# A change to a kernel

A Trainium2 kernel in raw Bass. Each change is traced through the code before it is run; then its result is given, and at the end why.

## The inputs

The reference program's inputs, by name, type and shape:

~~~text
x: float32 [32, 256, 320]
ctx_2048: float32 [32, 120, 512]
fside_S_0: float32 [256]
L0_xattn_W_q: float32 [320, 320]
L0_xattn_W_k: float32 [512, 320]
L0_xattn_W_v: float32 [512, 320]
L0_xattn_W_k_ip: float32 [512, 320]
L0_xattn_W_v_ip: float32 [512, 320]
L0_xattn_W_out: float32 [320, 320]
L0_xattn_b_out: float32 [320]
~~~

## The kernel

This version passes the check below. Parts that the changes do not touch are left out, as marked.

~~~python
import concourse.bass as bass
from concourse import mybir
from contextlib import ExitStack
B, S, C = 32, 256, 320
T_ALL, E = 120, 512
N_IP = 4
T = T_ALL - N_IP
H = 20
DH = C // H
SCALE = DH ** -0.5
SEM_SCALE = 0.5
EPS = 1e-12
P = 128
QB = S // P
KC, KE = 3, E // P
ROWS = [P, P, C - 2 * P]
PAIRS = H // 2
QUAD = 2 * DH
HU = 4
UNITS = H // HU * QB
ALL = B * UNITS
ZW = N_IP + 2 + DH
BLK = ZW + T + ZW
YW = ZW + T
CP = KC * P
KQ = 4
Q01, K_ROWS, K_TRANSPOSED, Q2 = range(KQ)
BACK = 5
PARTS = 3
COPIES = PARTS * P // QUAD
NORM_HEADS = ((0, 12), (12, H))
NORMS = len(NORM_HEADS)
def cross_attention(nc, x, xt01, xt2, ctxt, ipt, mask, wq, wk, wv, wki, wvi, wo, bo,
                    ident_c, headmask_c, ipmask_c, out):
    f32, f32r = mybir.dt.float32, mybir.dt.float32r
    ALU = mybir.AluOpType
    ACT = mybir.ActivationFunctionType
    AX = mybir.AxisListType.X
    ctx = ExitStack()
    with ctx:
        def sb(name, shape, dt=f32):
            return ctx.enter_context(nc.sbuf_tensor(name, shape, dt))
        def ps(name, shape):
            return ctx.enter_context(nc.psum_tensor(name, shape, f32))
        def sem(name):
            return ctx.enter_context(nc.semaphore(name))
        Wq = sb("Wq", [P, KC, CP])
        Wqhi, Wqlo = sb("Wqhi", [P, KC, CP], f32r), sb("Wqlo", [P, KC, CP], f32r)
        Wohi, Wolo = sb("Wohi", [P, KC, C], f32r), sb("Wolo", [P, KC, C], f32r)
        Wkhi, Wklo = sb("Wkhi", [P, KE, C], f32r), sb("Wklo", [P, KE, C], f32r)
        vchi, vclo = sb("vchi", [P, KE, C + P], f32r), sb("vclo", [P, KE, C + P], f32r)
        chi, clo = vchi[:, :, C:C + P], vclo[:, :, C:C + P]
        ident, ones = sb("ident", [P, P]), sb("ones", [P, P])
        headmask = sb("headmask", [P, 2])
        ipmask = sb("ipmask", [H * N_IP, C])
        smask = sb("smask", [P, QB])
        expo = sb("expo", [P, 1])
        ipinv = sb("ipinv", [P, B * N_IP])
        ipnorm = sb("ipnorm", [P, 1])
        kipT = sb("kipT", [P, KC, B * N_IP])
        kiphi = sb("kiphi", [P, KC, B * N_IP], f32r)
        kiplo = sb("kiplo", [P, KC, B * N_IP], f32r)
        kdiphi = sb("kdiphi", [P, KC, 2, B * N_IP], f32r)
        kdiplo = sb("kdiplo", [P, KC, 2, B * N_IP], f32r)
# ... lines 65 to 71 left out
        qhi = [sb(f"qhi{i}", [P, KC, S], f32r) for i in range(2)]
        qlo = [sb(f"qlo{i}", [P, KC, S], f32r) for i in range(2)]
# ... lines 74 to 76 left out
        kdhi, kdlo = sb("kdhi", [P, KC, 2, T_ALL], f32r), sb("kdlo", [P, KC, 2, T_ALL], f32r)
        qs = [sb(f"qs{i}", [P, PAIRS, S], f32r) for i in range(2)]
        ks = [sb(f"ks{i}", [P, PAIRS, 2 * T_ALL], f32r) for i in range(2)]
# ... lines 80 to 96 left out
        on = [on_both[:, i] for i in range(2)]
# ... lines 98 to 101 left out
        def early(buffer, k, n):
            flat = buffer[:].rearrange("p a b -> p (a b)" if len(buffer.shape) == 3 else
                                       "p a b c -> p (a b c)")
            return flat[:, 0:k * n].rearrange("p (k n) -> p k n", k=k)
# ... lines 106 to 113 left out
        vip_dram = nc.dram_tensor("vip_scratch", (B, N_IP, C), f32, kind="Internal").ap()
        wq_in, wk_in, ip_in, wvo_in = sem("wq_in"), sem("wk_in"), sem("ip_in"), sem("wvo_in")
        consts_in, vip_out = sem("consts_in"), sem("vip_out")
# ... lines 117 to 119 left out
        qs_in = [sem(f"qs_in{i}") for i in range(2)]
        ks_in = [sem(f"ks_in{i}") for i in range(2)]
        stored = [sem(f"stored{i}") for i in range(2)]
        w_high, w_split, stacks_cleared = sem("w_high"), sem("w_split"), sem("stacks_cleared")
        ip_power, ip_diag, ip_spread_mm = sem("ip_power"), sem("ip_diag"), sem("ip_spread_mm")
        preset, expo_set, ip_squared = sem("preset"), sem("expo_set"), sem("ip_squared")
        ip_norm_mm, ip_k_mm, ip_v_mm = sem("ip_norm_mm"), sem("ip_k_mm"), sem("ip_v_mm")
        kip_split, kdip_ready = sem("kip_split"), sem("kdip_ready")
        ip_floor, ip_inv, kip_ready, vip_ready = (sem("ip_floor"), sem("ip_inv"), sem("kip_ready"),
                                                  sem("vip_ready"))
        scores_mm, max_done, exp_done = sem("scores_mm"), sem("max_done"), sem("exp_done")
# ... lines 131 to 135 left out
        k_low, kd_ready, vbd_ready = sem("k_low"), sem("kd_ready"), sem("vbd_ready")
        q_low, g_spread = sem("q_low"), sem("g_spread")
        split_hi, x_split, context_split, oT_done = (sem("split_hi"), sem("x_split"),
                                                     sem("context_split"), sem("oT_done"))
# ... lines 140 to 147 left out
        N_CONSTS = 16 * 4
        def wait(eng, s, n):
            if not isinstance(n, int) or n > 0:
                eng.wait_ge(s, n)
        def is_unit(b, u):
            return not isinstance(b, int) or 0 <= UNITS * b + u < ALL
        def is_batch(b):
            return not isinstance(b, int) or 0 <= b < B
        def every_batch(eng, batch):
            for b in range(-2, B + 2):
                batch(b, b % 2, b // 2)
        def parts_in(s, pair):
            return s, 16 * COPIES * (pair + 1)
        def slot(u):
            u %= UNITS
            return slice(u % QB * H + u // QB * HU, u % QB * H + u // QB * HU + HU)
        def some_heads(t, part):
            h0, h1 = NORM_HEADS[part]
            pattern = "p (q h) z -> p q h z" if len(t.shape) == 3 else "p (q h) -> p q h"
            return t[:].rearrange(pattern, q=QB)[:, :, h0:h1]
        @block.sync
        def _(sp):
            def load_wq():
                sp.dma_start(Wq[:, 0:2, 0:C], wq[0:2 * P, :].rearrange("(k p) n -> p k n", p=P)).then_inc(
                    wq_in, 16)
                for half in range(2):
                    sp.dma_start(Wq[ROWS[2] * half:ROWS[2] * (half + 1), 2, 0:C], wq[2 * P:C, :]).then_inc(
                        wq_in, 16)
            def load_other_weights():
                for dst, src, s in ((Wk, wk, wk_in), (ipT, ipt, ip_in), (Wki, wki, ip_in), (Wvi, wvi, ip_in),
                                    (Wv, wv, wvo_in)):
                    src = src if dst is ipT else src.rearrange("(k p) n -> p k n", p=P)
                    sp.dma_start(dst[:], src).then_inc(s, 16)
                sp.dma_start(Wo[:, 0:2, :], wo[0:2 * P, :].rearrange("(k p) n -> p k n", p=P)).then_inc(
                    wvo_in, 16)
                sp.dma_start(Wo[0:ROWS[2], 2, :], wo[2 * P:C, :]).then_inc(wvo_in, 16)
                sp.dma_start(Wo[ROWS[2]:ROWS[2] + 1, 2, :], bo).then_inc(wvo_in, 16)
            def load_batch(b, par):
                sp.dma_start(xT[par][:, 0:2, :], xt01[b]).then_inc(batch_in[par], 16)
                for half in range(2):
                    sp.dma_start(xT[par][ROWS[2] * half:ROWS[2] * (half + 1), 2, :], xt2[b]).then_inc(
                        batch_in[par], 16)
                sp.dma_start(cT[par][:], ctxt[b]).then_inc(batch_in[par], 16)
            def copy_parts(stack, hi, lo, parts, s):
                for r in range(P // QUAD):
                    n = len(range(r, PAIRS, P // QUAD))
                    for i, part in enumerate(parts):
                        src = (hi, lo)[part][QUAD * r:QUAD * (r + 1), 0:n]
                        if len(src.shape) == 4:
                            src = src.rearrange("p m e t -> p m (e t)")
                        sp.dma_start(stack[QUAD * i:QUAD * (i + 1), r:PAIRS:P // QUAD, :].bitcast(f32),
                                     src.bitcast(f32)).then_inc(s, 16)
            load_wq()
            load_batch(0, 0)
            load_other_weights()
            def batch(b, par, pair):
                if is_batch(b + 3):
                    wait(sp, context_split, b + 2)
                    load_batch(b + 3, 1 - par)
                if isinstance(b, int) and b == -1:
                    sp.wait_ge(vip_ready, 1)
                    sp.dma_start(vip_dram.rearrange("b n c -> (b n) c"), vip[:]).then_inc(vip_out, 16)
                    sp.wait_ge(vip_out, 16)
                if is_batch(b):
                    wait(sp, vbd_ready, b - 1)
                    sp.dma_start(viprep[par][:], vip_dram[b].unsqueeze(0).broadcast_to(
                        [H, N_IP, C])).then_inc(vip_in[par], 16)
                    wait(sp, back_free, BACK * (b - 1))
                    sp.dma_start(xn[par][:], x[b].rearrange("(q p) c -> p q c", p=P)).then_inc(
                        xn_in[par], 16)
                if is_batch(b - 2):
                    wait(sp, back_free, BACK * (b - 1))
                    sp.dma_start(out[b - 2].rearrange("(q p) c -> p q c", p=P), y[par][:]).then_inc(
                        stored[par], 16)
                if is_batch(b + 2):
                    sp.wait_ge(kd_ready, b + 3)
                    copy_parts(ks[par], kdhi, kdlo, (0, 1, 0), ks_in[par])
                    sp.wait_ge(q_low, 2 * (b + 3))
                    copy_parts(qs[par], qhi[par], qlo[par], (0, 0, 1), qs_in[par])
            every_batch(sp, batch)
            for par in range(2):
                sp.wait_ge(stored[par], 16 * (B // 2))
        @block.tensor
        def _(pe):
            mm, tr = nc.tensor.matmul, nc.tensor.transpose
            pe.wait_ge(preset, 1)
            pe.wait_ge(w_split, 2)
            def image_prompt():
                pe.wait_ge(ip_in, 16 * 3)
                for m in range(KC):
                    for k in range(KE):
                        last = mm(yP[0][0:ROWS[m], 0, m * P:(m + 1) * P], Wki[:, k, m * P:m * P + ROWS[m]],
                                  ipT[:, k, :], start=k == 0, stop=k == KE - 1)
                last.then_inc(ip_k_mm, 1)
                pe.wait_ge(ip_squared, 1)
                for k in range(KE):
                    last = mm(transP[:, 0:1], ipT2[:, k, :], ones[:, 0:1], start=k == 0, stop=k == KE - 1)
                last.then_inc(ip_norm_mm, 1)
                for k in range(KE):
                    last = mm(scoresP[0][:, 0:C], ipT[:, k, :], Wvi[:, k, :], start=k == 0, stop=k == KE - 1)
                last.then_inc(ip_v_mm, 1)
                pe.wait_ge(ip_diag, 1)
                mm(scoresP[1][:, 0:P], ones[:], diag[:, 0, :], start=True, stop=True).then_inc(ip_spread_mm, 1)
            def units_may_start():
                pe.wait_ge(kip_ready, 1)
                pe.wait_ge(vip_ready, 1)
                pe.wait_ge(ip_inv, 1)
                pe.wait_ge(w_split, 4)
            def products_of(dst, operands):
                for n, (stationary, moving) in enumerate(operands):
                    last = mm(dst, stationary, moving, start=n == 0, stop=n == len(operands) - 1)
                return last
            def kq(b, par, pair, piece):
                if not is_batch(b):
                    return
                if piece == Q01:
                    wait(pe, vg_free, b)
                wait(pe, kq_free, KQ * b + piece)
                if piece != K_TRANSPOSED:
                    pe.wait_ge(context_split if piece == K_ROWS else x_split, b + 1)
                if piece in (Q01, Q2):
                    for m in (0, 1) if piece == Q01 else (2,):
                        cols = slice(m * P, (m + 1) * P)
                        last = products_of(sharedP[:, m % 2 * S:m % 2 * S + S], [
                            (w[:, k, cols], x_[:, k, :]) for k in range(KC - 1)
                            for w, x_ in ((Wqhi, xhi), (Wqlo, xhi), (Wqhi, xlo))] + [
                            (Wqhi[:, KC - 1, cols], x_[:, KC - 1, :]) for x_ in (xhi, xlo)])
                elif piece == K_ROWS:
                    if isinstance(b, int) and b == 0:
                        pe.wait_ge(w_split, 3)
                    last = products_of(sharedP[:, 0:C], [
                        (c[:, k, :], w[:, k, :]) for k in range(KE)
                        for c, w in ((chi, Wkhi), (chi, Wklo), (clo, Wkhi))])
                else:
                    for m in range(KC):
                        last = tr(sharedP[0:ROWS[m], m * T:(m + 1) * T], k_rows[:, m * P:m * P + ROWS[m]],
                                  ident[0:T, 0:T])
                last.then_inc(kq_mm, 1)
            def vg(b, par, pair, piece):
                if not is_batch(b):
                    return
                if isinstance(b, int) and b < 3:
                    pe.wait_ge(kq_free, KQ * (b + 1))
                else:
                    pe.wait_ge(back_free, BACK * (b - 2))
                products_of(sharedP[:, 0:C + P], [
                    (c[:, k, :], w[:, k, :]) for k in range(KE)
                    for c, w in ((chi, vchi), (chi, vclo), (clo, vchi))]).then_inc(vg_mm, 1)
            def back(b, par, pair, piece):
                if not is_batch(b):
                    return
                if piece == 0:
                    if isinstance(b, int):
                        pe.wait_ge(vg_free, min(b + 3, B))
                        pe.wait_ge(kq_free, KQ * min(b + 4, B))
                    else:
                        pe.wait_ge(kq_free, KQ * (b + 4))
                    pe.wait_ge(pip_done, b + 1)
                wait(pe, back_free, BACK * b + piece)
# ... lines 307 to 330 left out
            def scores(b, par, pair, u):
                if not is_unit(b, u):
                    return
                g, q = u // QB, u % QB
                if u == 0:
                    pe.wait_ge(*parts_in(qs_in[par], pair))
                    pe.wait_ge(*parts_in(ks_in[par], pair))
                    if isinstance(b, int) and b == 0:
                        pe.wait_ge(stacks_cleared, 1)
                wait(pe, exp_done, UNITS * b + u - 1)
                for j in range(2):
                    last = mm(scoresP[u % 2][:, 2 * T_ALL * j:2 * T_ALL * (j + 1)],
                              qs[par][:, 2 * g + j, q * P:(q + 1) * P], ks[par][:, 2 * g + j, :],
                              start=True, stop=True)
                last.then_inc(scores_mm, 1)
            def transposes(b, par, u):
                if not is_unit(b, u):
                    return
                pe.wait_ge(exp_done, UNITS * b + u + 1)
                wait(pe, probT_ready, UNITS * b + u)
                for h in range(HU):
                    last = tr(transP[0:T, h * P:(h + 1) * P], prob[:, (2 * par + u) % 4, h, :], ident[:])
                last.then_inc(trans_mm, 1)
            def products(b, par, u):
                if not is_unit(b, u):
                    return
                if u == 0:
                    pe.wait_ge(g_spread, b + 1)
                pe.wait_ge(probT_ready, UNITS * b + u + 1)
                wait(pe, zlo_done, UNITS * b + u - 1)
                for h in range(HU):
                    r = h % 2
                    last = mm(yP[u % 2][:, h // 2, r * YW:(r + 1) * YW], probT[:, u % 2, h, :],
                              rhs[par][:, u // QB * 2 + h // 2, r * ZW:r * ZW + YW], start=True, stop=True)
                last.then_inc(y_mm, 1)
            SHARED = [(back, -2, 2), (back, -2, 3), (back, -2, 4), (vg, 1, 0), (kq, 2, Q01),
                      (kq, 2, K_ROWS), (kq, 2, K_TRANSPOSED), (kq, 2, Q2), (back, -1, 0), (back, -1, 1)]
            def batch(b, par, pair):
                for u in range(UNITS):
                    what, off, piece = SHARED[u]
                    what(b + off, (par + off) % 2, pair + (par + off) // 2, piece)
                    if u == 4 and isinstance(b, int) and b == -2:
                        image_prompt()
                    if u == 0 and isinstance(b, int) and b == -1:
                        units_may_start()
                    if u + 2 < UNITS:
                        scores(b, par, pair, u + 2)
                    else:
                        scores(b + 1, 1 - par, pair + par, u + 2 - UNITS)
                    transposes(b, par, u)
                    if u:
                        products(b, par, u - 1)
                    else:
                        products(b - 1, 1 - par, UNITS - 1)
            every_batch(pe, batch)
        @block.scalar
        def _(act):
            copy = nc.scalar.copy
            act.dma_start(ident[:], ident_c).then_inc(consts_in, 16)
            act.dma_start(headmask[:], headmask_c).then_inc(consts_in, 16)
            act.dma_start(ipmask[:], ipmask_c).then_inc(consts_in, 16)
            act.dma_start(smask[:], mask).then_inc(consts_in, 16)
            act.wait_ge(preset, 1)
            act.wait_ge(wq_in, 16 * 3)
            nc.scalar.mul(Wqhi[:], Wq[:], SCALE).then_inc(w_high, 1)
            def wk_high():
                act.wait_ge(wk_in, 16)
                copy(Wkhi[:], Wk[:]).then_inc(w_high, 1)
            def wv_wo_high():
                act.wait_ge(wvo_in, 16 * 4)
                copy(vchi[:, :, 0:C], Wv[:]).then_inc(w_high, 1)
                copy(Wohi[:, 0:2, :], Wo[:, 0:2, :])
                copy(Wohi[0:ROWS[2] + 1, 2, :], Wo[0:ROWS[2] + 1, 2, :]).then_inc(w_high, 1)
            def image_prompt():
                act.wait_ge(ip_k_mm, 1)
                copy(kipT[:, 0:2, :], yP[0][:, 0, 0:2 * P].rearrange("p (m n) -> p m n", m=2))
                copy(kipT[0:ROWS[2], 2, :], yP[0][0:ROWS[2], 0, 2 * P:3 * P]).then_inc(kip_ready, 1)
                act.wait_ge(ip_v_mm, 1)
                copy(vip[:], scoresP[0][:, 0:C]).then_inc(vip_ready, 1)
                act.wait_ge(ip_spread_mm, 1)
                copy(ipinv[:], scoresP[1][:, 0:P]).then_inc(ip_inv, 1)
            def kq(b, par, pair, piece):
                if not is_batch(b):
                    return
                act.wait_ge(kq_mm, KQ * b + piece + 1)
                if piece == Q01:
                    if not isinstance(b, int) or b > 1:
                        act.wait_ge(*parts_in(qs_in[par], pair - 1))
                    q = sharedP[:, 0:2 * S].rearrange("p (m s) -> p m s", m=2)
                    copy(qhi[par][:, 0:2, :], q)
                    copy(qlo[par][:, 0:2, :].bitcast(f32), q).then_inc(kq_free, 1)
                elif piece == Q2:
                    copy(qhi[par][0:ROWS[2], 2, :], sharedP[0:ROWS[2], 0:S])
                    copy(qlo[par][0:ROWS[2], 2, :].bitcast(f32), sharedP[0:ROWS[2], 0:S]).then_inc(kq_free, 1)
                elif piece == K_ROWS:
                    wait(act, kd_ready, b)
                    copy(k_rows, sharedP[0:T, 0:C]).then_inc(kq_free, 1)
                else:
                    for r, m0, m1 in ((P, 0, 2), (ROWS[2], 2, 3)):
                        k = sharedP[0:r, m0 * T:m1 * T].rearrange("p (m t) -> p m t", t=T)
                        copy(khi[0:r, m0:m1], k)
                        last = copy(klo[0:r, m0:m1].bitcast(f32), k)
                    last.then_inc(kq_free, 1)
            def vg(b, par, pair, piece):
                if not is_batch(b):
                    return
                act.wait_ge(vg_mm, b + 1)
                wait(act, y_mm, UNITS * (b - 1))
                copy(rhs[par][:, 0, ZW:YW], sharedP[0:T, C:C + T])
                copy(ip_products[:], sharedP[0:T, C + T:C + T_ALL])
                for r in range(2):
                    at = r * YW + ZW - DH
                    last = copy(rhs[par][:, :, at:at + DH],
                                sharedP[0:T, 0:C].rearrange("p (j r d) -> p r j d", r=2, d=DH)[:, r])
                last.then_inc(vg_free, 1)
            def back(b, par, pair, piece):
                if not is_batch(b):
                    return
                if piece < 3:
                    act.wait_ge(back_mm, BACK * b + piece + 1)
                if piece == 0:
                    copy(pipT[:], sharedP[0:H * N_IP, 0:S]).then_inc(back_free, 1)
                elif piece == 1:
                    copy(oThi[:, 0:2, :], sharedP[:, 0:2 * S].rearrange("p (m s) -> p m s", m=2)
                         ).then_inc(oT_done, 1)
                elif piece == 2:
                    copy(oThi[0:ROWS[2], 2, :], sharedP[0:ROWS[2], 0:S]).then_inc(oT_done, 1)
            def split(b, par, pair, piece):
                if not is_batch(b):
                    return
                if piece == 0:
                    act.wait_ge(batch_in[par], 64 * (pair + 1))
                    wait(act, kq_mm, KQ * b)
                    copy(xhi[:], xT[par][:]).then_inc(split_hi, 1)
                else:
                    wait(act, vg_mm, b)
                    copy(vchi[:, :, C:C + T_ALL], cT[par][:]).then_inc(split_hi, 1)
            def evac_trans(b, par, u):
                if not is_unit(b, u):
                    return
                act.wait_ge(trans_mm, UNITS * b + u + 1)
                wait(act, y_mm, UNITS * b + u - 1)
                copy(probT[:, u % 2, :, :], transP[0:T, :].rearrange("t (h s) -> t h s", h=HU)
                     ).then_inc(probT_ready, 1)
            def exp_unit(b, par, u):
                if not is_unit(b, u):
                    return
                act.wait_ge(max_done, UNITS * b + u + 1)
                wait(act, yp_done, UNITS * b + u - 3)
                if u == 0:
                    wait(act, fused_done, b - 1)
                sc = scoresP[u % 2][:, 0:HU * T_ALL].rearrange("p (h t) -> p h t", h=HU)
                copy(sip[par][:, slot(u), :], sc[:, :, T:T_ALL])
                for h in range(HU):
                    last = nc.scalar.activation(prob[:, (2 * par + u) % 4, h, :], sc[:, h, 0:T], ACT.Exp,
                                                bias=negmax[:, u % 2, h:h + 1])
                last.then_inc(exp_done, 1)
            BANK_FIRST = (0, 8, 9)
            SHARED = [(back, -2, 2), (back, -2, 3), (back, -2, 4), (vg, 1, 0), (kq, 2, Q01),
                      (kq, 2, K_ROWS), (kq, 2, K_TRANSPOSED), (kq, 2, Q2), (back, -1, 0), (back, -1, 1)]
            def batch(b, par, pair):
                for u in range(UNITS):
                    what, off, piece = SHARED[u]
                    if u in BANK_FIRST:
                        what(b + off, (par + off) % 2, pair + (par + off) // 2, piece)
                    if u + 1 < UNITS:
                        exp_unit(b, par, u + 1)
                    else:
                        exp_unit(b + 1, 1 - par, 0)
                    if u not in BANK_FIRST:
                        what(b + off, (par + off) % 2, pair + (par + off) // 2, piece)
                    evac_trans(b, par, u)
                    if u == 4 and is_batch(b - 1):
                        act.wait_ge(fsh_done, b)
                        wait(act, pip_done, b - 1)
                        nc.scalar.activation(fexp[:], fsh[:], ACT.Exp).then_inc(fexp_done, 1)
                    if u in (1, 3):
                        split(b + 2, par, pair + 1, u // 3)
                    if isinstance(b, int) and b == -2:
                        if u == 1:
                            wk_high()
                        if u == 4:
                            image_prompt()
                            wv_wo_high()
            every_batch(act, batch)
        @block.vector
        def _(dve):
            v = nc.vector
            v.memset(ones[:], 1.0)
            v.memset(Wq[:, :, C:CP], 0.0)
            for t in (khi, klo, kipT):
                v.memset(t[ROWS[2]:, 2, :].bitcast(f32), 0.0)
            for t in (vchi, vclo):
                v.memset(t[:, :, C + T_ALL:].bitcast(f32), 0.0)
            for i in range(2):
                for r in range(2):
                    v.memset(rhs[i][:, :, r * YW + N_IP:r * YW + N_IP + 1], 1.0)
                    v.memset(rhs[i][:, :, r * YW + N_IP + 1:r * YW + N_IP + 2], 0.0)
            v.memset(oTlo[ROWS[2]:ROWS[2] + 1, 2, :].bitcast(f32), 0.0)
            v.memset(oThi[ROWS[2]:ROWS[2] + 1, 2, :].bitcast(f32), 1.0).then_inc(preset, 1)
            dve.wait_ge(w_high, 1)
            v.scalar_tensor_tensor(Wqlo[:], Wq[:], SCALE, Wqhi[:].bitcast(f32), ALU.mult,
                                   ALU.subtract).then_inc(w_split, 1)
            dve.wait_ge(w_split, 1)
            low_rows = slice(ROWS[2], P)
            v.tensor_copy(Wqhi[low_rows, 2, :], Wqlo[low_rows, 2, :].bitcast(f32)).then_inc(w_split, 1)
            def one_off_work():
                dve.wait_ge(w_high, 2)
                v.tensor_tensor(Wklo[:], Wk[:], Wkhi[:].bitcast(f32), ALU.subtract).then_inc(w_split, 1)
                dve.wait_ge(ip_in, 16 * 3)
                v.tensor_tensor(ipT2[:], ipT[:], ipT[:], ALU.mult).then_inc(ip_squared, 1)
                dve.wait_ge(ip_norm_mm, 1)
                v.tensor_scalar(ipnorm[:], transP[:, 0:1], EPS * EPS, 1.0 / SEM_SCALE ** 2,
                                ALU.max, ALU.mult).then_inc(ip_floor, 1)
                dve.wait_ge(kip_ready, 1)
                v.tensor_copy(kiphi[:], kipT[:]).then_inc(kip_split, 1)
                dve.wait_ge(kip_split, 1)
                v.tensor_tensor(kiplo[:], kipT[:], kiphi[:].bitcast(f32), ALU.subtract).then_inc(kip_split, 1)
                dve.wait_ge(ip_power, 1)
                dve.wait_ge(consts_in, N_CONSTS)
                v.tensor_scalar(diag[:, 0, :], ident[:], ipnorm[:], None, ALU.mult).then_inc(ip_diag, 1)
                dve.wait_ge(w_high, 4)
                v.tensor_tensor(vclo[:, :, 0:C], Wv[:], vchi[:, :, 0:C].bitcast(f32), ALU.subtract)
                v.tensor_tensor(Wolo[:, 0:2, :], Wo[:, 0:2, :], Wohi[:, 0:2, :].bitcast(f32), ALU.subtract)
                last_rows = slice(0, ROWS[2] + 1)
                v.tensor_tensor(Wolo[last_rows, 2, :], Wo[last_rows, 2, :], Wohi[last_rows, 2, :].bitcast(f32),
                                ALU.subtract).then_inc(w_split, 1)
            def clear_stacks():
                for i in range(2):
                    v.memset(qs[i][PARTS * QUAD:, :, :].bitcast(f32), 0.0)
                    last = v.memset(ks[i][PARTS * QUAD:, :, :].bitcast(f32), 0.0)
                last.then_inc(stacks_cleared, 1)
            def evac_zlo(b, par, u):
                if not is_unit(b, u):
                    return
                if u == 0:
                    wait(dve, on_done, b - 1)
                z = yP[u % 2][:, :, 0:2 * (YW + T)].rearrange("p k (r x) -> p k r x", r=2)[:, :, :, 0:ZW]
                last = v.tensor_copy(zlo[par][:, slot(u), :].rearrange("p (k r) z -> p k r z", r=2), z)
                last.then_inc(zlo_done, 1)
            def row_max(b, par, u):
                if not is_unit(b, u):
                    return
                sc = scoresP[u % 2][:, 0:HU * T_ALL].rearrange("p (h t) -> p h t", h=HU)
                dve.wait_ge(scores_mm, UNITS * b + u + 1)
                wait(dve, exp_done, UNITS * b + u - 1)
                v.tensor_reduce(negmax[:, u % 2, :], sc[:, :, 0:T], AX, ALU.max, negate=True
                                ).then_inc(max_done, 1)
# ... lines 579 to 608 left out
            def split_x(b, par):
                if not is_batch(b):
                    return
                dve.wait_ge(split_hi, 2 * b + 1)
                v.tensor_tensor(xlo[:], xT[par][:], xhi[:].bitcast(f32), ALU.subtract).then_inc(x_split, 1)
            def norms(b, par, part):
                if not is_batch(b):
                    return
                dve.wait_ge(zlo_done, UNITS * b + NORM_HEADS[part][1] // HU * QB)
                l = some_heads(zlo[par], part)[:, :, :, N_IP]
                v.scalar_tensor_tensor(some_heads(floor2, part), l, EPS * EPS, l, ALU.mult,
                                       ALU.mult).then_inc(floor_done, 1)
                wait(dve, on_done, b)
                v.reciprocal(some_heads(rl, part), l).then_inc(rl_done, 1)
                dve.wait_ge(floor_done, NORMS * b + part + 1)
                wait(dve, rnorm_done, NORMS * b)
                v.tensor_tensor(some_heads(norm2c, part), some_heads(norm2[par], part),
                                some_heads(floor2, part), ALU.max).then_inc(norm2c_done, 1)
            def per_head(t):
                return t[:].unsqueeze(2).broadcast_to([P, QB * H, N_IP])
            def ip_scores(b, par):
                if not is_batch(b):
                    return
                dve.wait_ge(rnorm_done, NORMS * (b + 1))
                v.tensor_tensor(cosn[:], zlo[par][:, :, 0:N_IP], per_head(rnorm), ALU.mult).then_inc(cos_done, 1)
                dve.wait_ge(cos_done, b + 1)
                dve.wait_ge(exp_done, UNITS * (b + 1))
# ... lines 636 to 641 left out
            def ip_probs(b, par):
# ... lines 643 to 649 left out
                v.tensor_tensor(fscale[:].rearrange("p (q h) -> p q h", q=QB),
                                frec[:].rearrange("p (q h) -> p q h", q=QB),
                                smask[:].unsqueeze(2).broadcast_to([P, QB, H]), ALU.mult).then_inc(fscale_done, 1)
                dve.wait_ge(fscale_done, b + 1)
                wait(dve, back_mm, BACK * (b - 1))
                v.tensor_tensor(pip[par][:].rearrange("p q (h n) -> p (q h) n", n=N_IP), fexp[:],
                                per_head(fscale), ALU.mult).then_inc(pip_done, 1)
            def low_output(b, piece):
                if not is_batch(b):
                    return
                dve.wait_ge(oT_done, 2 * b + piece)
                if piece == 1:
                    v.tensor_tensor(oTlo[:, 0:2, :], sharedP[:, 0:2 * S].rearrange("p (m s) -> p m s", m=2),
                                    oThi[:, 0:2, :].bitcast(f32), ALU.subtract).then_inc(back_free, 1)
                else:
                    v.tensor_tensor(oTlo[0:ROWS[2], 2, :], sharedP[0:ROWS[2], 0:S],
                                    oThi[0:ROWS[2], 2, :].bitcast(f32), ALU.subtract).then_inc(back_free, 1)
            def output(b, par, pair, q):
                if not is_batch(b):
                    return
                dve.wait_ge(back_mm, BACK * b + 4 + q)
                if q == 0:
                    dve.wait_ge(xn_in[par], 16 * (pair + 1))
                    wait(dve, stored[par], 16 * pair)
                v.tensor_tensor(y[par][:, q, :], sharedP[:, 0:C], xn[par][:, q, :], ALU.add).then_inc(back_free, 1)
            def batch(b, par, pair):
                for u in range(UNITS):
                    if u + 1 < UNITS:
                        row_max(b, par, u + 1)
                    else:
                        row_max(b + 1, 1 - par, 0)
                    if u >= 2:
                        y_times_p(b, par, u - 2)
                        evac_zlo(b, par, u - 2)
                    else:
                        y_times_p(b - 1, 1 - par, u - 2 + UNITS)
                        evac_zlo(b - 1, 1 - par, u - 2 + UNITS)
                    if u == 4:
                        g_blocks(b + 1, 1 - par)
                    if u == 1:
                        norms(b - 1, 1 - par, 1)
                    if u == 8:
                        norms(b, par, 0)
                    if u == 2:
                        split_x(b + 2, par)
                        if isinstance(b, int) and b == -2:
                            one_off_work()
                        if isinstance(b, int) and b == -1:
                            clear_stacks()
                    if u == 9:
                        low_output(b - 1, 1)
                    if u == 0:
                        low_output(b - 2, 2)
                    if u in (1, 2):
                        output(b - 2, par, pair - 1, u - 1)
                    if u == 3:
                        ip_scores(b - 1, 1 - par)
                    if u == 5:
                        ip_probs(b - 1, 1 - par)
            every_batch(dve, batch)
        @block.gpsimd
        def _(pool):
            g = nc.gpsimd
            def spread(dst, k, n):
                return g.tensor_tensor(dst, k.unsqueeze(2).broadcast_to([P, KC, 2, n]),
                                       headmask[:].unsqueeze(1).unsqueeze(3).broadcast_to([P, KC, 2, n]),
                                       ALU.mult)
            g.memset(expo[:], -0.5).then_inc(expo_set, 1)
            pool.wait_ge(expo_set, 1)
            pool.wait_ge(consts_in, N_CONSTS)
            def divide(b, par):
                if not is_batch(b):
                    return
                pool.wait_ge(rl_done, NORMS * (b + 1))
                wait(pool, back_mm, BACK * (b - 1))
                g.tensor_tensor(on[par][:].rearrange("p q (h d) -> p (q h) d", d=DH),
                                zlo[par][:, :, ZW - DH:ZW],
                                rl[:].unsqueeze(2).broadcast_to([P, QB * H, DH]), ALU.mult).then_inc(on_done, 1)
            def split_context(b, par):
                if not is_batch(b):
                    return
                pool.wait_ge(split_hi, 2 * b + 2)
                pool.wait_ge(x_split, b + 1)
                g.tensor_tensor(vclo[:, :, C:C + T_ALL], cT[par][:], vchi[:, :, C:C + T_ALL].bitcast(f32),
                                ALU.subtract).then_inc(context_split, 1)
            def low_q(b, par, piece):
                if not is_batch(b):
                    return
                pool.wait_ge(kq_free, KQ * b + 1 + piece)
                t = (slice(0, P), slice(0, 2)) if piece == Q01 else (slice(0, ROWS[2]), slice(2, 3))
                g.tensor_tensor(qlo[par][t], qlo[par][t].bitcast(f32), qhi[par][t].bitcast(f32),
                                ALU.subtract).then_inc(q_low, 1)
            def k_blocks(b, par, pair):
                if not is_batch(b):
                    return
                pool.wait_ge(kq_free, KQ * b + K_TRANSPOSED + 1)
                g.tensor_tensor(klo[:], klo[:].bitcast(f32), khi[:].bitcast(f32), ALU.subtract).then_inc(k_low, 1)
                if not isinstance(b, int) or b > 0:
                    pool.wait_ge(*parts_in(ks_in[1 - par], pair - 1 + par))
                spread(kdhi[:, :, :, 0:T], khi[:].bitcast(f32), T)
                pool.wait_ge(k_low, b + 1)
                spread(kdlo[:, :, :, 0:T], klo[:].bitcast(f32), T)
                if isinstance(b, int) and b == 0:
                    pool.wait_ge(kdip_ready, 1)
                wait(pool, scores_mm, UNITS * (b - 1))
                cols = bass.ds(b * N_IP, N_IP)
                for m in range(KC):
                    g.tensor_copy(kdhi[:, m, :, T:T_ALL], kdiphi[:, m, :, cols].bitcast(f32))
                    last = g.tensor_copy(kdlo[:, m, :, T:T_ALL], kdiplo[:, m, :, cols].bitcast(f32))
                last.then_inc(kd_ready, 1)
            def vip_blocks(b, par, pair):
                if not is_batch(b):
                    return
                pool.wait_ge(vip_in[par], 16 * (pair + 1))
                wait(pool, back_mm, BACK * (b - 1))
                g.tensor_tensor(vbd[par][:], viprep[par][:], ipmask[:], ALU.mult).then_inc(vbd_ready, 1)
            def inverse_norms(b, part):
                if not is_batch(b):
                    return
                pool.wait_ge(norm2c_done, NORMS * b + part + 1)
                wait(pool, cos_done, b)
                h0, h1 = NORM_HEADS[part]
                g.tensor_tensor(some_heads(rnorm, part), some_heads(norm2c, part),
                                expo[:].unsqueeze(2).broadcast_to([P, QB, h1 - h0]), ALU.pow).then_inc(rnorm_done, 1)
            def batch(b, par, pair):
                for u in range(UNITS):
                    if u == 4:
                        split_context(b + 2, par)
                        if isinstance(b, int) and b == -2:
                            pool.wait_ge(ip_floor, 1)
                            g.tensor_tensor(ipnorm[:], ipnorm[:], expo[:], ALU.pow).then_inc(ip_power, 1)
                    if u == 2:
                        inverse_norms(b - 1, 1)
                        divide(b - 1, 1 - par)
                    if u == 9:
                        inverse_norms(b, 0)
                    if u == 6:
                        low_q(b + 2, par, Q01)
                    if u == 6 and isinstance(b, int) and b == -2:
                        pool.wait_ge(kip_split, 2)
                        spread(kdiphi[:], kiphi[:].bitcast(f32), B * N_IP)
                        spread(kdiplo[:], kiplo[:].bitcast(f32), B * N_IP).then_inc(kdip_ready, 1)
                    if u == 7:
                        k_blocks(b + 2, par, pair + 1)
                    if u == 8:
                        low_q(b + 2, par, Q2)
                    if u == 0:
                        vip_blocks(b - 1, 1 - par, pair - 1 + par)
            every_batch(pool, batch)
def kernel(**inputs):
    import numpy as np
    import concourse.bacc as bacc
    from concourse.bass_utils import run_bass_kernel_spmd
    f = {k: np.asarray(a) for k, a in inputs.items()}
    x, c = f["x"], f["ctx_2048"]
    xt = x.transpose(0, 2, 1)
    ct = c.transpose(0, 2, 1).reshape(B, KE, P, T_ALL)
    ip = c[:, T:, :].reshape(B * N_IP, KE, P)
    heads_of_rows = np.arange(P) // DH
    arrays = {
# ... lines 810 to 818 left out
        "ident": np.eye(P, dtype=np.float32),
        "headmask": (heads_of_rows[:, None] % 2 == np.arange(2)[None]).astype(np.float32),
        "ipmask": (np.arange(H * N_IP)[:, None] // N_IP == np.arange(C)[None] // DH).astype(np.float32),
    }
    nc = bacc.Bacc("TRN2", target_bir_lowering=False, num_devices=1)
    ins, args = {}, []
    for name, a in arrays.items():
        a = np.ascontiguousarray(a)
        ins[f"in_{name}"] = a
        args.append(nc.dram_tensor(f"in_{name}", a.shape, mybir.dt.from_np(a.dtype), kind="ExternalInput").ap())
    args.append(nc.dram_tensor("out_y", (B, S, C), mybir.dt.float32, kind="ExternalOutput").ap())
# ... lines 830 to 833 left out
~~~

## The check

Each version is built for the chip and then run in the instruction-level simulator with its race detector on. The run must end, and the outputs must be finite and agree with the reference within bounds. A version can fail by a data race, a semaphore race, a deadlock, NaN or inf, wrong values, a read of memory that it has not written, or a refusal by the build. The simulator fills memory that was never written with NaN and refuses most reads of bytes that still belong to an earlier tile.

## Change 1, to the kernel above

~~~diff
--- before.py
+++ after.py
@@ -24,7 +24,7 @@
 YW = ZW + T
 CP = KC * P
 KQ = 4
-Q01, K_ROWS, K_TRANSPOSED, Q2 = range(KQ)
+Q01, Q2, K_ROWS, K_TRANSPOSED = range(KQ)
 BACK = 5
 PARTS = 3
 COPIES = PARTS * P // QUAD
@@ -158,6 +158,15 @@
                 batch(b, b % 2, b // 2)
         def parts_in(s, pair):
             return s, 16 * COPIES * (pair + 1)
+        def copy_parts(queue, stack, hi, lo, parts, s):
+            for r in range(P // QUAD):
+                n = len(range(r, PAIRS, P // QUAD))
+                for i, part in enumerate(parts):
+                    src = (hi, lo)[part][QUAD * r:QUAD * (r + 1), 0:n]
+                    if len(src.shape) == 4:
+                        src = src.rearrange("p m e t -> p m (e t)")
+                    queue.dma_start(stack[QUAD * i:QUAD * (i + 1), r:PAIRS:P // QUAD, :].bitcast(f32),
+                                    src.bitcast(f32)).then_inc(s, 16)
         def slot(u):
             u %= UNITS
             return slice(u % QB * H + u // QB * HU, u % QB * H + u // QB * HU + HU)
@@ -188,15 +197,6 @@
                     sp.dma_start(xT[par][ROWS[2] * half:ROWS[2] * (half + 1), 2, :], xt2[b]).then_inc(
                         batch_in[par], 16)
                 sp.dma_start(cT[par][:], ctxt[b]).then_inc(batch_in[par], 16)
-            def copy_parts(stack, hi, lo, parts, s):
-                for r in range(P // QUAD):
-                    n = len(range(r, PAIRS, P // QUAD))
-                    for i, part in enumerate(parts):
-                        src = (hi, lo)[part][QUAD * r:QUAD * (r + 1), 0:n]
-                        if len(src.shape) == 4:
-                            src = src.rearrange("p m e t -> p m (e t)")
-                        sp.dma_start(stack[QUAD * i:QUAD * (i + 1), r:PAIRS:P // QUAD, :].bitcast(f32),
-                                     src.bitcast(f32)).then_inc(s, 16)
             load_wq()
             load_batch(0, 0)
             load_other_weights()
@@ -220,10 +220,11 @@
                     sp.dma_start(out[b - 2].rearrange("(q p) c -> p q c", p=P), y[par][:]).then_inc(
                         stored[par], 16)
                 if is_batch(b + 2):
+                    if b > -2:
+                        sp.wait_ge(q_low, 2 * (b + 3))
+                        copy_parts(sp, qs[par], qhi[par], qlo[par], (0, 0, 1), qs_in[par])
                     sp.wait_ge(kd_ready, b + 3)
-                    copy_parts(ks[par], kdhi, kdlo, (0, 1, 0), ks_in[par])
-                    sp.wait_ge(q_low, 2 * (b + 3))
-                    copy_parts(qs[par], qhi[par], qlo[par], (0, 0, 1), qs_in[par])
+                    copy_parts(sp, ks[par], kdhi, kdlo, (0, 1, 0), ks_in[par])
             every_batch(sp, batch)
             for par in range(2):
                 sp.wait_ge(stored[par], 16 * (B // 2))
@@ -246,13 +247,13 @@
                 for k in range(KE):
                     last = mm(scoresP[0][:, 0:C], ipT[:, k, :], Wvi[:, k, :], start=k == 0, stop=k == KE - 1)
                 last.then_inc(ip_v_mm, 1)
+            def image_prompt_norms():
                 pe.wait_ge(ip_diag, 1)
                 mm(scoresP[1][:, 0:P], ones[:], diag[:, 0, :], start=True, stop=True).then_inc(ip_spread_mm, 1)
             def units_may_start():
                 pe.wait_ge(kip_ready, 1)
                 pe.wait_ge(vip_ready, 1)
                 pe.wait_ge(ip_inv, 1)
-                pe.wait_ge(w_split, 4)
             def products_of(dst, operands):
                 for n, (stationary, moving) in enumerate(operands):
                     last = mm(dst, stationary, moving, start=n == 0, stop=n == len(operands) - 1)
@@ -286,6 +287,8 @@
             def vg(b, par, pair, piece):
                 if not is_batch(b):
                     return
+                if b == 0:
+                    pe.wait_ge(w_split, 4)
                 if isinstance(b, int) and b < 3:
                     pe.wait_ge(kq_free, KQ * (b + 1))
                 else:
@@ -364,14 +367,16 @@
                               rhs[par][:, u // QB * 2 + h // 2, r * ZW:r * ZW + YW], start=True, stop=True)
                 last.then_inc(y_mm, 1)
             SHARED = [(back, -2, 2), (back, -2, 3), (back, -2, 4), (vg, 1, 0), (kq, 2, Q01),
-                      (kq, 2, K_ROWS), (kq, 2, K_TRANSPOSED), (kq, 2, Q2), (back, -1, 0), (back, -1, 1)]
+                      (kq, 2, Q2), (kq, 2, K_ROWS), (kq, 2, K_TRANSPOSED), (back, -1, 0), (back, -1, 1)]
             def batch(b, par, pair):
                 for u in range(UNITS):
                     what, off, piece = SHARED[u]
                     what(b + off, (par + off) % 2, pair + (par + off) // 2, piece)
-                    if u == 4 and isinstance(b, int) and b == -2:
+                    if u == 7 and b == -2:
                         image_prompt()
-                    if u == 0 and isinstance(b, int) and b == -1:
+                    if u == 3 and b == -1:
+                        image_prompt_norms()
+                    if u == 8 and b == -1:
                         units_may_start()
                     if u + 2 < UNITS:
                         scores(b, par, pair, u + 2)
@@ -405,8 +410,10 @@
                 act.wait_ge(ip_k_mm, 1)
                 copy(kipT[:, 0:2, :], yP[0][:, 0, 0:2 * P].rearrange("p (m n) -> p m n", m=2))
                 copy(kipT[0:ROWS[2], 2, :], yP[0][0:ROWS[2], 0, 2 * P:3 * P]).then_inc(kip_ready, 1)
+            def image_prompt_values():
                 act.wait_ge(ip_v_mm, 1)
                 copy(vip[:], scoresP[0][:, 0:C]).then_inc(vip_ready, 1)
+            def image_prompt_norms():
                 act.wait_ge(ip_spread_mm, 1)
                 copy(ipinv[:], scoresP[1][:, 0:P]).then_inc(ip_inv, 1)
             def kq(b, par, pair, piece):
@@ -487,7 +494,7 @@
                 last.then_inc(exp_done, 1)
             BANK_FIRST = (0, 8, 9)
             SHARED = [(back, -2, 2), (back, -2, 3), (back, -2, 4), (vg, 1, 0), (kq, 2, Q01),
-                      (kq, 2, K_ROWS), (kq, 2, K_TRANSPOSED), (kq, 2, Q2), (back, -1, 0), (back, -1, 1)]
+                      (kq, 2, Q2), (kq, 2, K_ROWS), (kq, 2, K_TRANSPOSED), (back, -1, 0), (back, -1, 1)]
             def batch(b, par, pair):
                 for u in range(UNITS):
                     what, off, piece = SHARED[u]
@@ -509,9 +516,15 @@
                     if isinstance(b, int) and b == -2:
                         if u == 1:
                             wk_high()
-                        if u == 4:
+                        if u == 7:
                             image_prompt()
                             wv_wo_high()
+                            image_prompt_values()
+                    if b == -1 and u == 0:
+                        act.wait_ge(q_low, 2)
+                        copy_parts(act, qs[0], qhi[0], qlo[0], (0, 0, 1), qs_in[0])
+                    if b == -1 and u == 3:
+                        image_prompt_norms()
             every_batch(act, batch)
         @block.vector
         def _(dve):
@@ -534,6 +547,11 @@
             dve.wait_ge(w_split, 1)
             low_rows = slice(ROWS[2], P)
             v.tensor_copy(Wqhi[low_rows, 2, :], Wqlo[low_rows, 2, :].bitcast(f32)).then_inc(w_split, 1)
+            def spread_ip(dst, k):
+                n = B * N_IP
+                return v.tensor_tensor(dst[:], k[:].bitcast(f32).unsqueeze(2).broadcast_to([P, KC, 2, n]),
+                                       headmask[:].unsqueeze(1).unsqueeze(3).broadcast_to([P, KC, 2, n]),
+                                       ALU.mult)
             def one_off_work():
                 dve.wait_ge(w_high, 2)
                 v.tensor_tensor(Wklo[:], Wk[:], Wkhi[:].bitcast(f32), ALU.subtract).then_inc(w_split, 1)
@@ -546,8 +564,11 @@
                 v.tensor_copy(kiphi[:], kipT[:]).then_inc(kip_split, 1)
                 dve.wait_ge(kip_split, 1)
                 v.tensor_tensor(kiplo[:], kipT[:], kiphi[:].bitcast(f32), ALU.subtract).then_inc(kip_split, 1)
+                dve.wait_ge(consts_in, N_CONSTS)
+                spread_ip(kdiphi, kiphi)
+                dve.wait_ge(kip_split, 2)
+                spread_ip(kdiplo, kiplo).then_inc(kdip_ready, 1)
                 dve.wait_ge(ip_power, 1)
-                dve.wait_ge(consts_in, N_CONSTS)
                 v.tensor_scalar(diag[:, 0, :], ident[:], ipnorm[:], None, ALU.mult).then_inc(ip_diag, 1)
                 dve.wait_ge(w_high, 4)
                 v.tensor_tensor(vclo[:, :, 0:C], Wv[:], vchi[:, :, 0:C].bitcast(f32), ALU.subtract)
@@ -775,9 +796,6 @@
                 for u in range(UNITS):
                     if u == 4:
                         split_context(b + 2, par)
-                        if isinstance(b, int) and b == -2:
-                            pool.wait_ge(ip_floor, 1)
-                            g.tensor_tensor(ipnorm[:], ipnorm[:], expo[:], ALU.pow).then_inc(ip_power, 1)
                     if u == 2:
                         inverse_norms(b - 1, 1)
                         divide(b - 1, 1 - par)
@@ -785,14 +803,13 @@
                         inverse_norms(b, 0)
                     if u == 6:
                         low_q(b + 2, par, Q01)
-                    if u == 6 and isinstance(b, int) and b == -2:
-                        pool.wait_ge(kip_split, 2)
-                        spread(kdiphi[:], kiphi[:].bitcast(f32), B * N_IP)
-                        spread(kdiplo[:], kiplo[:].bitcast(f32), B * N_IP).then_inc(kdip_ready, 1)
                     if u == 7:
+                        low_q(b + 2, par, Q2)
+                    if u == 8:
                         k_blocks(b + 2, par, pair + 1)
-                    if u == 8:
-                        low_q(b + 2, par, Q2)
+                        if b == -2:
+                            pool.wait_ge(ip_floor, 1)
+                            g.tensor_tensor(ipnorm[:], ipnorm[:], expo[:], ALU.pow).then_inc(ip_power, 1)
                     if u == 0:
                         vip_blocks(b - 1, 1 - par, pair - 1 + par)
             every_batch(pool, batch)
~~~

### Trace

**1. The diff, hunk by hunk.**
- Constants: the `kq` piece numbers become Q01=0, Q2=1, K_ROWS=2, K_TRANSPOSED=3.
- `copy_parts` moves to the outer scope and takes a `queue`.
- SP: the `qs` copy now comes before `sp.wait_ge(kd_ready, b + 3)`, and is skipped at b=-2.
- PE: the `ip_spread_mm` matmul is split off, `w_split` 4 moves to `vg(0)`, SHARED is reordered, image_prompt moves to u=7, norms to (-1, 3), and units_may_start to (-1, 8).
- ACT: image_prompt is split into three parts, SHARED is reordered, and the first `qs[0]` copy is issued on ACT at (-1, 0).
- DVE: `spread_ip` writes `kdiphi` and `kdiplo` in one_off_work.
- Pool: the ip spreads are removed, `ip_power` moves to u=8, `low_q` Q2 to u=7, and `k_blocks` to u=8.

**2. Piece counts.** PE increments `kq_mm` in the order Q01, Q2, K_ROWS, K_TRANSPOSED. ACT waits `KQ * b + piece + 1` at u=4..7 in the same order. Pool `low_q` waits `kq_free` at `KQ * b + 1 + piece`, which is 1 and 2 for b=0. `k_blocks` waits for 4. `sharedP` reuse on PE waits `KQ * b + piece`. The numbering is consistent.

**3. Does the startup deadlock?** PE K_ROWS(0) at u=6 needs `w_split` 3. DVE gives it after `w_high` 2, which ACT gives at u=1. PE image_prompt at u=7 needs `ip_squared`, which DVE gives with no further PE wait. DVE then takes `ip_norm_mm`, `kip_ready` (ACT, u=7) and `consts_in`, and gives `kdip_ready`. Pool `k_blocks(0)` proceeds, then waits `ip_floor` and gives `ip_power`. DVE gives `ip_diag`, takes `w_high` 4 from ACT `wv_wo_high`, and gives `w_split` 4. PE `vg(0)` at (-1, 3) passes, then the spread matmul runs and ACT copies `ipinv`. ACT's wait for `q_low` 2 at (-1, 0) is met by Pool at u=6 and 7 of b=-2. No cycle appears.

**4. `spread_ip` operands.** Its first input is `[P, KC, 2, n]` from SBUF and its second is `headmask`; both start at partition 0. `kiphi` is complete by `dve.wait_ge(kip_split, 1)`, `kiplo` by `kip_split` 2, and `headmask` by `consts_in`. These are legal and ordered.

**5. Does `clear_stacks` still follow the prompt value matmuls?** `w_high` 4 no longer implies `ip_v_mm`. Before `clear_stacks`, however, DVE runs `split_x(1)`, which waits `split_hi` 3. ACT gives that at (-1, 1), after its own `act.wait_ge(ip_v_mm, 1)`. This closes.

**6. Early aliases and `ipinv`.** The views that `early` makes are in left-out lines. `kd_ready` 1 no longer implies `ip_v_mm`, so whether `ks[0]` carries `Wvi` cannot be settled. `g_blocks` is also left out. If it reads `ipinv`, `vg_free` 1 now comes before that copy, and only an unseen wait would order it. Both stay open.

**7. The first `qs[0]` copy on ACT.** `q_low` 2 covers `qhi` and `qlo` of batch 0, because Pool waited on ACT's `kq_free` 1 and 2. The twelve DMAs add 16 × 12 = 192, and PE waits `parts_in(qs_in[0], 0)` = 192. SP's next increments of `qs_in[0]` follow `q_low` 6. That follows ACT Q01(2), which waited for 192. The semaphore counts are in order.

**8. What protects `qs[par]` from being overwritten while `scores` reads it?** At batch b, SP writes `qs[par]` for batch b+2. PE `scores(b, ...)` reads the same buffer:
`qs[par][:, 2 * g + j, q * P:(q + 1) * P]`.
Before the change, SP first waited `kd_ready` at b+3. `k_blocks(b+2)` waits `wait(pool, scores_mm, UNITS * (b - 1))` with its own b. For batch 2 that is `scores_mm` ≥ 10, meaning all ten units of batch 0. That wait covered both `ks` and `qs`.

After the change the `qs` copy has only this guard:
`sp.wait_ge(q_low, 2 * (b + 3))`.

**9. Run by hand for SP b=0.** The waits before the copy are `context_split` 2 for `load_batch(3, 1)`, `vbd_ready` -1 (skipped), `back_free` -5 (skipped), and then `q_low` 6. The sixth `q_low` is `low_q(2, 0, Q2)`, Pool at u=7 of batch 0, which waits `kq_free` 4·2+2 = 10. ACT gives this at u=5 after `kq_mm` 10, which is PE `kq(2, Q2)` at u=5.

In PE program order, loop step u issues `scores(0, u + 2)`. When `kq(2, Q2)` is issued at u=5, only scores up to unit 6 precede it. Units 7, 8 and 9 are issued in steps 5, 6 and 7, after the shared piece of each step.

Does another path carry those units? ACT before its u=5 `kq` has run `exp_unit(0, 6)`, so it knows `scores` up to unit 6. Pool before u=7 has `vip_blocks(-1)`, `inverse_norms(-1)` and `divide(-1)` (all empty), `split_context(2)` and `low_q(2, Q01)`. `split_context(2)` follows `split_hi` 6 and `x_split` 3, from steps 1 to 3. None implies unit 8 or 9.

**10. Do the bytes overlap?** Unit 9 has g=4, q=1 and reads pair slots 8 and 9, columns 128:256, on all partitions. The copy with r=0 writes slots `0:10:4` = 0, 4, 8 with all 256 columns, and r=1 writes 1, 5, 9. They overlap on partitions 0..95. A DMA write and a PE read of the same SBUF bytes are unordered.

**11. Middle and last trips.** At b=15, SP also waits `back_free` 70 and `vbd_ready` 14. These concern batches 13 and 14, not `scores(15, 8..9)`. At b=29, the last copy (for batch 31) has the same gap. The ACT wait in `kq` Q01 on `parts_in(qs_in[par], pair - 1)` protects `qhi`/`qlo` against the older copy, not `qs` against PE.

**12. The `ks` copy.** It still follows `kd_ready`, hence `scores_mm` 10(b+1), and is safe in steady state.

**13. Weighing.** The certain fault is the lost write-after-read order on `qs[par]`. It is present from SP b=0 onward on every schedule, because no semaphore path exists. The two open startup questions of step 6 would, if real, mostly be races as well. No deadlock or semaphore miscount was found. The forecast is that the race detector reports the DMA into `qs[0]` against the late `scores` matmuls of batch 0.

Verdict before the run: it fails with a data race (chance of passing: 4 in 100).

### Result

The version failed with a data race.

~~~text
RaceCondition: Single-core race (core 0)
WRITE(qs0) without proper synchronization with prior op READ(qs0) which is PE instruction #220, but this WRITE is only synchronized with PE instructions through #197. The current op is SDMA packets on HWDGE queue of SP (qSPDynamicHW) engines 0,1,2,3,4,5,6,7,8,9,10,11,12,13,14,15 (#66 on engine 0).
Prior Instruction I-1517 :  PE Matmult wait:S[exp_done]>=7 out=[dt.float32@scoresP0_set:[[512, 128], [1, 240]]] in=[dt.float32r@ks0_set+1920:[[2400, 128], [1, 240]], dt.float32r@qs0_set+2048:[[2560, 128], [1, 128]]] start_tensor_calc=True stop_tensor_calc=True tile_size=(128, 128) tile_position=(0, 0) 
Current Instruction I-126 :  SP DMACopy wait:S[q_low]>=6 out=[dt.float32@qs0_set:[[2560, 32], [1024, 3], [1, 256]]] in=[dt.float32@qhi0_set:[[768, 32], [256, 3], [1, 256]]] queue=qSPDynamicHW mode=Copy oob_is_err=True cce_op=AluOpType.bypass single_packet=False ant_dge_precooked=False  update:S[qs_in0]+=16
~~~

## Trying a fix

Steps 8 to 10 found it. I-126, waiting only for `q_low` 6, writes slots 0, 4, 8 of `qs0`; I-1517 (`exp_done` 7, offset 2048) is batch 0's unit 8 reading slot 8. The repair needs `scores_mm` at `UNITS * (b + 1)` on SP before the copy.

~~~diff
--- before.py
+++ after.py
@@ -223,4 +223,5 @@
                     if b > -2:
                         sp.wait_ge(q_low, 2 * (b + 3))
+                        wait(sp, scores_mm, UNITS * (b + 1))
                         copy_parts(sp, qs[par], qhi[par], qlo[par], (0, 0, 1), qs_in[par])
                     sp.wait_ge(kd_ready, b + 3)
~~~

The wait puts every matmul that reads `qs[par]` for batch b before the copy for batch b+2; at b=-1 it is skipped, as nothing was read yet. `kd_ready` b+3, taken next by SP, already needs the same `scores_mm` count, so no new cycle is expected. PE alone raises `scores_mm`, in order, so later increments are safe. The remaining risk is a later startup alias or left-out wait, small because the run already reached batch 0's last units. Chance of passing: 91 in 100.

The patched version passed the check.

The pass confirms that `scores_mm` was the missing order, and it shows no second fault in the simulator; the patched version was not run on a chip. The patch cures the fault and keeps every part of the change, including the `qs` copy ahead of `kd_ready`. It gives up only the overlap of that copy with the last reads of its own destination. No other printed place needs the same mend.

## Why change 1 failed

The rule comes from the message: a DMA's write must be synchronized with a compute engine's prior read of the same bytes. Before the change, `sp.wait_ge(kd_ready, b + 3)` stood ahead of both copies and carried the `scores_mm` wait of `k_blocks`. The Trainium skill's architecture page says that engines synchronize only through semaphores and that unsynced access to the same memory is a real hazard. A chip could therefore score batch 0 with queries of batch 2 (not run).

The trace in hindsight. Steps 8 to 10 decided it: the lost `kd_ready` guard, `q_low` 6 reached from u=5, and the overlap of the bytes. They worked unit 9; the message names unit 8, which step 9 also lists as unordered.

Step 11 is false in "These concern batches 13 and 14": `back_free` 70 = 5 × 14 and `vbd_ready` 14 both count batches 0 to 13, so the newest is 13. Its conclusion stands.

Step 6 rested on left-out lines (the `early` views and `g_blocks`) and left both doubts open. The patched version leaves those lines as they were and passed, so the simulator found no fault there; the chip is not settled by that. The absence of a startup deadlock in step 3 is likewise borne out by that pass.

To carry over. When a copy is moved ahead of a wait that it shared with another copy, follow that wait to every reader it covered, and check that the moved copy still waits for the last read of its own destination, not only for its source.
